# A change to a kernel

A Trainium2 kernel in raw Bass. Each change is traced through the code before it is run; then its result is given, and at the end why.

## The inputs

From the reference program:

~~~python
kernel_name = 'mk_gps_d1_gnn_r8_7c1fde'
~~~

The reference program's inputs, by name, type and shape:

~~~text
x: float32 [2500, 512]
src: int32 [40000]
dst: int32 [40000]
edge_type_10: int32 [40000]
edge_weight: float32 [40000]
L0_gnn_Wq: float32 [2, 512, 512]
L0_gnn_bq: float32 [2, 512]
L0_gnn_Wk: float32 [2, 512, 512]
L0_gnn_bk: float32 [2, 512]
L0_gnn_Wv: float32 [2, 512, 512]
L0_gnn_bv: float32 [2, 512]
L0_gnn_Ws: float32 [2, 512, 512]
L0_gnn_bs: float32 [2, 512]
L0_gnn_W1: float32 [512, 1024]
L0_gnn_b1: float32 [1024]
L0_gnn_W2: float32 [1024, 512]
L0_gnn_b2: float32 [512]
L0_gnn_ln_g: float32 [512]
L0_gnn_ln_b: float32 [512]
L0_mix_W_in: float32 [512, 512]
L0_mix_b_in: float32 [512]
L0_mix_Wq: float32 [64, 32]
L0_mix_Wk: float32 [64, 32]
L0_mix_Wv: float32 [64, 64]
L0_mix_W_out: float32 [512, 512]
L0_mix_b_out: float32 [512]
L0_ffn_w_gate: float32 [1408, 512]
L0_ffn_w_up: float32 [1408, 512]
L0_ffn_w_down: float32 [512, 1408]
~~~

## The kernel

This version passes the check below. Parts that the changes do not touch are left out, as marked.

~~~python
from contextlib import ExitStack
import concourse.bass as bass
from concourse import mybir
P = 128
N = 2500
C = 512
KC = C // P
H = 8
D = C // H
E = 40000
LAYERS = 2
NT = -(-N // P)
NP = NT * P
LAST = N - (NT - 1) * P
ET = -(-E // P)
EK = -(-ET // P)
CH = 16
G = -(-(ET + NT - 1) // CH)
SLOTS = CH * G
RUN = G * P
USED = ET + NT - 1
# ... lines 22 to 25 left out
NODES = GN * P
NEG = -1e30
EPS = 1e-5
F1 = 2 * C
FFN = 1408
FK = FFN // P
SL = 32
# ... lines 33 to 38 stand in the diff
I32 = mybir.dt.int32
ALU = mybir.AluOpType
# ... lines 41 to 50 left out
    def sb(self, name, shape, dt=F32):
        return self.stack.enter_context(self.nc.sbuf_tensor(f"{self.prefix}_{name}", shape, dt))
    def ps(self, name, shape, dt=F32):
        return self.stack.enter_context(self.nc.psum_tensor(f"{self.prefix}_{name}", shape, dt))
    def sem(self, name):
        self.sems.append(self.nc.alloc_semaphore(f"{self.prefix}_{name}"))
        return self.sems[-1]
class Chain:
    def __init__(self, engine, sem, base=0):
        self.engine, self.sem, self.base, self.n = engine, sem, base, 0
    def then(self, ins):
        ins.then_inc(self.sem, 1)
        self.n += 1
    def wait(self):
        self.engine.wait_ge(self.sem, self.base + self.n)
def one(ap):
    return ap.rearrange("p o c -> p (o c)")
def product(pe, out, left, right, start, stop):
    for n, (i, j) in enumerate(((0, 1), (1, 0), (0, 0))):
        last = pe.matmul(out, left[i], right[j], start=start and n == 0, stop=stop and n == 2)
# ... lines 71 to 82 left out
def make_constants(nc, mem, T):
    T["ident"] = mem.sb("ident", [P, P])
    T["identb"] = mem.sb("identb", [P, P], BF16)
    T["lane"] = mem.sb("lane", [P, P])
# ... lines 87 to 90 left out
    T["part"] = mem.sb("part", [P, 1])
    T["minus_part"] = mem.sb("minus_part", [P, 1])
    ident, identb, lane, laneb = T["ident"], T["identb"], T["lane"], T["laneb"]
    with ExitStack() as stack:
        m = Memory(nc, stack, "const")
        flip = m.ps("flip", [H, P])
        zeroed, built, masks, flipped, done = (m.sem(x) for x in ("zeroed", "built", "masks", "flipped", "done"))
        with nc.Block() as block:
# ... lines 99 to 111 left out
            def _(vec):
                vec.wait_ge(built, 2)
                vec.tensor_copy(identb[:], ident[:]).then_inc(done, 1)
                vec.tensor_copy(laneb[:], lane[:]).then_inc(done, 1)
                vec.tensor_reduce(T["head_of"][:], ident[:].rearrange("p (c h) -> p h c", h=H), AX.X,
                                  ALU.add).then_inc(masks, 1)
                vec.tensor_reduce(T["chunk_of"][:], ident[:].rearrange("p (c h) -> p c h", h=H), AX.X,
                                  ALU.add).then_inc(masks, 1)
                vec.wait_ge(flipped, 1)
                vec.tensor_copy(T["of_head"][:], flip[:]).then_inc(done, 1)
            @block.tensor
# ... lines 123 to 128 stand in the diff
    T["tile_of"], T["k_arrival"], T["v_arrival"] = (numbers[r:r + 32, :] for r in (0, 32, 64))
    T["local"] = mem.sb("local", [P, SLOTS + U // 2])
# ... lines 131 to 139 stand in the diff
        m = Memory(nc, stack, "disorder")
        R, W = 125, E // 125
        here = m.sb("here", [R, W], I32)
        after = m.sb("after", [R, W], I32)
        down = m.sb("down", [R, W])
# ... lines 145 to 147 left out
        landed, filled, steps, counted, summed = (m.sem(s) for s in ("landed", "filled", "steps", "counted", "summed"))
# ... lines 149 to 176 left out
    with ExitStack() as stack:
# ... lines 178 to 183 left out
        tiles = m.sb("tiles", [P, 2, ET], I32)
        key = m.sb("key", [P, ET])
        before = m.sb("before", [P, P])
# ... lines 187 to 262 left out
def index_edges(nc, a, T, ordered):
    with ExitStack() as stack:
        m = Memory(nc, stack, "index")
        raw = m.sb("raw", [P, 2, EK, P], I32)
        rows = m.sb("rows", [P, 2, EK, P])
# ... lines 268 to 280 left out
        slot = m.sb("slot", [P, SLOTS])
        part = m.sb("part", [P, 1])
# ... lines 283 to 292 left out
        okh = m.sb("okh", [P, SLOTS])
# ... lines 294 to 299 stand in the diff
        psb = m.ps("psb", [P, NT])
# ... lines 301 to 311 left out
            = (m.sem(x) for x in ("landed", "filled", "built", "steps", "counted", "summed", "picked", "placed",
                                  "spread", "turned", "ends", "ends_sum"))
# ... lines 314 to 317 left out
        with nc.Block() as block:
# ... lines 319 to 328 left out
            def _(sp):
                sp.wait_ge(filled, 2)
                whole = (EK - 1) * P * P
                def load(k, edges):
                    sp.dma_start(raw[:, k, 0:EK - 1, :],
                                 edges[0:whole].rearrange("(k p e) -> p k e", p=P, e=P)).then_inc(landed, 16)
                    sp.dma_start(raw[0:full, k, EK - 1, :],
                                 edges[whole:whole + full * P].rearrange("(p e) -> p e", e=P)).then_inc(landed, 16)
                    sp.dma_start(raw[full:full + 1, k, EK - 1, 0:rest],
                                 edges[E - rest:E].rearrange("(p e) -> p e", p=1)).then_inc(landed, 16)
# ... lines 339 to 344 left out
                        load(k, a[name])
# ... lines 346 to 352 stand in the diff
                vec.wait_ge(landed, 96)
                c.then(vec.tensor_scalar(rows[:, 0], raw[:, 0], 1.0, None, ALU.add))
                c.then(vec.tensor_copy(rows[:, 1], raw[:, 1]))
# ... lines 356 to 390 left out
                ident = T["ident"][0:NT, 0:NT]
# ... lines 392 to 405 left out
                for r, first in (("k_arrival", 1), ("v_arrival", V_FIRST)):
                    at = slice(32, 64) if first == 1 else slice(64, 96)
# ... lines 408 to 421 left out
                c.then(vec.tensor_tensor(T["local"][:, 0:SLOTS], dst[:], step[:], ALU.add))
                c.wait()
                vec.nop().then_inc(localised, 1)
                c.then(vec.tensor_scalar(okl[:], T["local"][:, 0:SLOTS], 0.0, None, ALU.is_ge))
                c.then(vec.tensor_scalar(okh[:], T["local"][:, 0:SLOTS], float(P), None, ALU.is_lt))
# ... lines 427 to 437 left out
                vec.nop().then_inc(spread_done, 1)
# ... lines 439 to 441 left out
                for n, (g, k) in enumerate(flip_groups):
# ... lines 443 to 459 stand in the diff
                c.then(vec.tensor_tensor(neq[:], endv[:].unsqueeze(2).to_broadcast([H, 2 * CH, 2 * CH]),
                                         endv[:].unsqueeze(1).to_broadcast([H, 2 * CH, 2 * CH]), ALU.not_equal))
                c.wait()
                c.then(vec.tensor_scalar(T["linked"][:], neq[:], NEG, None, ALU.mult))
# ... lines 464 to 495 left out
def normalise_project(nc, a, T, xn_dram, k_dram, v_dram, base_dram, ternary):
    with ExitStack() as stack:
        layer, XB = 0, 3
        m = Memory(nc, stack, f"proj{layer}")
        names = ("s", "k", "v", "q")
        RAW = 4
        S_, K_, V_, Q_ = range(4)
        raw = m.sb("raw", [P, RAW, C])
        w = m.sb("w", [P, 2, 4 * KC, C], F32R)
        bias = m.sb("bias", [P, 4, C])
        x = m.sb("x", [P, XB, C])
# ... lines 507 to 513 stand in the diff
        bias_in = m.sem("bias_in")
# ... lines 515 to 520 left out
        turned, xT_ready, projected, ready, split, rounded, biased = (
            m.sem(s) for s in ("turned", "xT_ready", "projected", "ready", "split", "rounded", "biased"))
        qp = T["q_parts"]
        UNITS = 3 * FK
        quant = raw[:].rearrange("p r (c e) -> p r c e", e=P)
# ... lines 526 to 532 stand in the diff
        unit_out = [m.sem(f"unit_out{b}") for b in range(RAW)]
        (sized, signed, plain, sizing, halved, chosen, unit_turned, taken, rests, rest_out) = (
            m.sem(n) for n in ("sized", "signed", "plain", "sizing", "halved", "chosen", "unit_turned", "taken", "rests",
# ... lines 536 to 541 left out
        def scale_of(u):
            f, kind = divmod(u, 3)
            return ternary["means"][:, kind, f * KC:(f + 1) * KC] if kind < 2 else down_scale[:, f, :]
        with nc.Block() as block:
            @block.sync
            def _(sp):
# ... lines 548 to 573 left out
                def store_unit(u):
                    f, kind = divmod(u, 3)
                    sp.wait_ge(taken, u + 1)
                    at = slice(f * P, (f + 1) * P)
# ... lines 578 to 646 left out
            def _(act):
# ... lines 648 to 672 left out
                def take(u):
                    act.wait_ge(unit_turned, u + 1)
                    act.copy(mag[:, u % RAW], psW[u % 2][:]).then_inc(taken, 1)
                ln.root(act, 0)
                ln.root(act, 1)
                for i in range(4 * KC):
                    act.wait_ge(w_in[i % RAW], i // RAW * 16 + 16)
# ... lines 680 to 704 stand in the diff
                    act.dma_start(k_dram[i * P:(i + 1) * P, :], out[:, i % 2, K_ - 1, :]).then_inc(kv_out[i % 2], 16)
                    for u in units(i):
# ... lines 707 to 714 stand in the diff
            def _(vec):
# ... lines 716 to 722 left out
                def low(i):
                    vec.wait_ge(xT_high, i + 1)
                    vec.tensor_tensor(xT[:, i % 2, 1].rearrange("p k n -> p (k n)"), psT[i % 2][:],
                                      xT[:, i % 2, 0].rearrange("p k n -> p (k n)").bitcast(F32),
                                      ALU.subtract).then_inc(xT_ready, 1)
                sizes = Chain(vec, sizing)
                def size_up(u):
# ... lines 730 to 743 stand in the diff
                    if kind == 2:
# ... lines 745 to 747 left out
                        vec.tensor_tensor(rest[:], psW[u % 2][:], mag[:, u % RAW].bitcast(F32), ALU.subtract
# ... lines 749 to 751 left out
                for i in range(4 * KC):
                    vec.wait_ge(w_highs, i + 1)
                    vec.tensor_tensor(w[:, 1, i, :], raw[:, i % RAW, :], w[:, 0, i, :].bitcast(F32),
                                      ALU.subtract).then_inc(w_lows, 1)
# ... lines 756 to 765 stand in the diff
                    if j == S_:
                        vec.wait_ge(biased, i + 1)
                        vec.tensor_tensor(enc[:, b, :], psP[j][:], enc[:, b, :], ALU.add).then_inc(ready, 1)
# ... lines 769 to 786 stand in the diff
                        size_up(u)
                    add(i, V_)
                    for u in units(i):
                        choose(u)
# ... lines 791 to 798 stand in the diff
                pool.wait_ge(bias_in, 16 * 4)
                for i in range(NT):
# ... lines 801 to 803 left out
                    pool.tensor_tensor(enc[:, i % 2, :], x[:, i % XB, :], bias[:, S_, :], ALU.add).then_inc(biased, 1)
                    if i == NT - 1 - XB:
                        pool.wait_ge(turned, i + 1)
# ... lines 807 to 809 left out
def combine_project(nc, a, T, agg_dram, enc_dram, k_dram, v_dram, base_dram):
    with ExitStack() as stack:
        layer, XB = 1, 3
        m = Memory(nc, stack, f"proj{layer}")
        names = ("s", "k", "v", "q")
        RAW = 4
        S_, K_, V_, Q_ = range(4)
        raw = m.sb("raw", [P, RAW, C])
        w = m.sb("w", [P, 2, 4 * KC, C], F32R)
        bias = m.sb("bias", [P, 4, C])
        x = m.sb("x", [P, XB, C])
        agg = m.sb("agg", [P, XB, AW])
# ... lines 822 to 828 stand in the diff
        bias_in = m.sem("bias_in")
        w_highs, w_lows, xT_high = (m.sem(s) for s in ("w_highs", "w_lows", "xT_high"))
        x_in = [m.sem(f"x_in{b}") for b in range(XB)]
        enc_in = [m.sem(f"enc_in{b}") for b in range(2)]
# ... lines 833 to 840 stand in the diff
            def _(sp):
                def load(i):
                    sp.dma_start(agg[:, i % XB, :], agg_dram[i * P:(i + 1) * P, :]).then_inc(x_in[i % XB], 16)
# ... lines 844 to 892 left out
            def _(act):
                def high(i):
                    act.wait_ge(turned, i + 1)
                    act.copy(xT[:, i % 2, 0].rearrange("p k n -> p (k n)"), psT[i % 2][:]).then_inc(xT_high, 1)
                for i in range(4 * KC):
                    act.wait_ge(w_in[i % RAW], i // RAW * 16 + 16)
                    act.copy(w[:, 0, i, :], raw[:, i % RAW, :]).then_inc(w_highs, 1)
                    if i == KC - 1:
                        high(0)
                for i in range(NT):
                    if i + 1 < NT:
                        high(i + 1)
# ... lines 905 to 910 stand in the diff
            def _(vec):
                def combine_tile(i):
                    c = Chain(vec, steps, i * 3)
                    vec.wait_ge(x_in[i % XB], i // XB * 32 + 32)
                    at = agg[:, i % XB, 0:C].rearrange("p (h d) -> p h d", h=H)
# ... lines 916 to 923 left out
                    vec.tensor_tensor(x[:, i % XB, :], x[:, i % XB, :], agg[:, i % XB, 0:C], ALU.add
                                      ).then_inc(combined, 1)
                def low(i):
                    vec.wait_ge(xT_high, i + 1)
# ... lines 928 to 933 stand in the diff
                    vec.wait_ge(w_highs, i + 1)
                    vec.tensor_tensor(w[:, 1, i, :], raw[:, i % RAW, :], w[:, 0, i, :].bitcast(F32),
                                      ALU.subtract).then_inc(w_lows, 1)
# ... lines 937 to 939 left out
                for i in range(NT):
                    b = i % 2
                    if i + 1 < NT:
# ... lines 943 to 948 stand in the diff
                            vec.wait_ge(biased, i + 1)
                            vec.tensor_tensor(enc[:, b, :], psP[j][:], enc[:, b, :], ALU.add).then_inc(ready, 1)
# ... lines 951 to 967 stand in the diff
                for i in range(NT):
                    pool.wait_ge(enc_in[i % 2], i // 2 * 16 + 16)
                    pool.tensor_tensor(enc[:, i % 2, :], enc[:, i % 2, :], bias[:, S_, :], ALU.add).then_inc(biased, 1)
def node_tiles(nc, engine, T, slot, n):
    return nc.values_load_multi_w_load_instructions(T["tile_of"][0:1, bass.ds(slot, n)], engines=[engine.engine],
                                                    min_val=0, max_val=NT - 1)[1]
# ... lines 974 to 981 stand in the diff
        B, R = 4, 8
        AB = 4
# ... lines 984 to 1009 stand in the diff
        pse, psb = psQ[2][0:H, 0:2 * CH], psQ[2][:, 2 * CH:4 * CH]
        wt = psQ[3][:, 0:16 * H].rearrange("p (s u h) -> p s u h", s=2, h=H)
        lane = psQ[3][:, 16 * H:16 * H + P]
        landed = [m.sem(f"landed{u}") for u in range(NB)]
        rows_in = [m.sem(f"rows_in{half}") for half in range(2)]
        started, hotT_ready, queried, multiplied, reduced, distant, padded = (
            m.sem(x) for x in ("started", "hotT_ready", "queried", "multiplied", "reduced", "distant", "padded"))
        nearby, turned, in_rows, steps, ends_done, ends_in, best_done, best_out, ready, exped, returned, stored = (
            m.sem(x) for x in ("nearby", "turned", "in_rows", "steps", "ends_done", "ends_in", "best_done", "best_out",
                               "ready", "exped", "returned", "stored"))
        laned, staged, hots, beside, weighted, summed, blank, evicted, kept = (
            m.sem(x) for x in ("laned", "staged", "hots", "beside", "weighted", "summed", "blank", "evicted", "kept"))
        agg_out = [m.sem(f"agg_out{b}") for b in range(AB)]
        k_arrived, v_arrived = m.sem("k_arrived"), m.sem("v_arrived")
        local = T["local"]
# ... lines 1025 to 1028 left out
        with nc.Block() as block:
            @block.sync
            def _(sp):
                def arrive(n, signal):
                    sp.wait_ge(landed[(n + 1) % NB], n // NB * 16 + 16 if (n + 1) % NB else (n + 1) // NB * 16)
                    sp.sem_inc(signal, 1)
                BLOCKS = -(-USED // PER_ROWS)
                for k in range(BLOCKS):
                    n = min(PER_ROWS, USED - k * PER_ROWS)
                    if k >= 2:
                        sp.wait_ge(hotT_ready, (k - 1) * (PER_ROWS // B))
# ... lines 1040 to 1045 stand in the diff
                sp.wait_ge(stored, len(parts))
                sp.sem_inc(v_arrived, V_FIRST - 1)
                for t in range(ET):
# ... lines 1049 to 1055 stand in the diff
                for t in range(ET):
                    if t >= NB:
                        pool.wait_ge(multiplied, t - NB + NT + 1)
                        pool.sem_inc(started, 1)
                    gather(t, k_dram, t)
                for t in range(ET):
                    n = ET + t
                    if t < NB:
                        pool.wait_ge(multiplied, min(n - NB + NT + 1, USED))
                    else:
                        pool.wait_ge(weighted, t - NB + NT + 1)
                    pool.sem_inc(started, 1)
# ... lines 1068 to 1100 stand in the diff
                                    ).then_inc(in_rows, 1)
                vec.wait_ge(in_rows, len(parts))
                c.then(vec.tensor_tensor_scan(run, same[:, 0:RUN], rows, NEG, ALU.add, ALU.max))
# ... lines 1104 to 1111 left out
                vec.tensor_copy(lane, T["lane"][:]).then_inc(laned, 1)
# ... lines 1113 to 1118 left out
                c.then(vec.tensor_tensor(back[:], psb.rearrange("p (e c) -> p e c", e=2),
                                         T["chunk_of"][:].unsqueeze(1).to_broadcast([P, 2, CH]), ALU.mult))
# ... lines 1121 to 1130 stand in the diff
                    s = slice(g * P, (g + k) * P)
                    vec.tensor_tensor(rows[:, s], rows[:, s], top[:, s], ALU.subtract).then_inc(ready, 1)
                for n, (g, k) in enumerate(parts):
                    vec.wait_ge(returned, n + 1)
                    vec.tensor_copy(by_g[:, g:g + k], pst[n % 2][:, 0:k, :].rearrange("p k (c h) -> p k c h", c=CH)
# ... lines 1136 to 1142 stand in the diff
                            vec.wait_ge(weighted, s - 8)
# ... lines 1144 to 1166 stand in the diff
                    k, at = divmod(j * B, PER_ROWS)
                    if at == 0:
                        act.wait_ge(rows_in[k % 2], k // 2 * 16 + 16)
                    act.activation(apart[:, j % 2, :], rows_at[k % 2][:, at * P:at * P + B * P], ACT.Abs,
                                   bias=T["minus_part"][:, 0:1]).then_inc(distant, 1)
                    if j >= 2:
                        act.wait_ge(queried, j * B - B)
# ... lines 1174 to 1185 left out
                act.wait_ge(blank, 1)
                act.sem_inc(evicted, 2)
                for d in range(NT):
                    full = act.value_load(T["full_at"][0:1, d:d + 1], min_val=1, max_val=SLOTS + 1)
                    act.wait_ge(summed, full if d < NT - 1 else USED + 1)
                    if d >= AB:
                        act.wait_ge(agg_out[d % AB], d // AB * 16)
# ... lines 1193 to 1219 stand in the diff
                    pe.wait_ge(nearby, n + 1)
                    if n >= 2:
                        pe.wait_ge(in_rows, n - 1)
# ... lines 1223 to 1228 stand in the diff
                pe.wait_ge(best_done, 1)
                pe.matmul(psb, T["of_head"][:], best[:], start=True, stop=True).then_inc(best_out, 1)
                for n, (g, k) in enumerate(parts):
# ... lines 1232 to 1236 left out
                    for j in range(k):
                        last = pe.transpose(pst[n % 2][:, j, :], rows[:, (g + j) * P:(g + j + 1) * P], T["ident"][:])
                    last.then_inc(returned, 1)
                for s in range(USED):
# ... lines 1241 to 1247 stand in the diff
                    for e, (lo, hi) in enumerate(halves):
                        last = pe.matmul(psA[:, bass.ds(d % 2, 1), e, 0:hi - lo].rearrange("p o w -> p (o w)"),
                                         hot[:, s % R, :], wv[:, s % R, lo:hi], start=False, stop=True,
                                         skip_group_check=True)
                    last.then_inc(summed, 1)
# ... lines 1253 to 1265 left out
    def stats(self, vec, row, turn=0):
# ... lines 1267 to 1277 left out
    def scale(self, vec, turn=0):
# ... lines 1279 to 1289 left out
            last = pe.transpose(psT[n % 2][:, k, :], tile[:, n, k * P:(k + 1) * P], T["ident"][:])
# ... lines 1291 to 1295 left out
        RAW = 4
# ... lines 1297 to 1550 left out
def combine_and_project_slices(nc, a, T, xn_dram, agg_dram, base_dram, y_dram, qT, folded):
    with ExitStack() as stack:
# ... lines 1553 to 1564 left out
        qsum = m.sb("qsum", [P, GN * H])
# ... lines 1566 to 1576 left out
        psQ = [m.ps(f"psQ{i}", [P, KC, 4 * D]) for i in range(2)]
# ... lines 1578 to 1582 left out
        agg = m.sb("agg", [P, GN, AW])
# ... lines 1584 to 1596 left out
        with nc.Block() as block:
# ... lines 1598 to 1785 left out
            def _(vec):
# ... lines 1787 to 1815 left out
                def combine(g, n):
                    at = agg[:, n, 0:C].rearrange("p (h d) -> p h d", h=H)
# ... lines 1818 to 1863 left out
                    vec.tensor_scalar(kdiag[:, e, :], T["ident"][:], ktop[:, e:e + 1], None, ALU.mult
                                      ).then_inc(s["ktopped"], 1)
# ... lines 1866 to 1886 left out
def gated_ffn(nc, a, T, ternary, x3_dram, y3_dram, out):
    with ExitStack() as stack:
        m = Memory(nc, stack, "ffn")
        W = {"gateT": m.sb("gateT", [P, KC, FFN], F32R), "upT": m.sb("upT", [P, KC, FFN], F32R),
# ... lines 1891 to 1901 left out
        psP = [m.ps(f"psP{i}", [P, NODES]) for i in range(KC)]
# ... lines 1903 to 1913 left out
        with nc.Block() as block:
            @block.sync
            def _(sp):
                sp.dma_start(y[:], rows_of(y3_dram, 0)).then_inc(y_in, 16)
                for f in range(FK):
                    at = slice(f * P, (f + 1) * P)
# ... lines 1920 to 2040 left out
            def _(vec):
# ... lines 2042 to 2047 left out
                def add(g, f, j):
                    s = (g * FK + f) * 2 + j
                    for k in range(2, KC):
                        half = sums[:, f % 2, j, k - 2, :]
# ... lines 2052 to 2090 left out
def gps_layer(nc, a, out):
    with ExitStack() as whole:
        kept = Memory(nc, whole, "kept")
        T = {}
        xn, k, v, base, y1, x3, y3 = (nc.dram_tensor(n, (NP, C), F32).ap() for n in (
            "xn_rows", "k_rows", "v_rows", "base_rows", "y1_rows", "x3_rows", "y3_rows"))
        agg_rows = nc.dram_tensor("agg_rows", (NP, AW), F32).ap()
        ternary = {"means": kept.sb("means", [P, 2, FK * KC]),
                   "rows": [nc.dram_tensor(n, (FFN, C if n != "down_rows" else 2 * C), F32).ap()
                            for n in ("gate_rows", "up_rows", "down_rows")]}
        make_constants(nc, kept, T)
        with ExitStack() as edges:
            share_edges(nc, Memory(nc, edges, "edges"), T)
            ordered = [nc.dram_tensor(n, (ET * P, 1), I32).ap() for n in ("ordered_dst", "ordered_src")]
            order_edges(nc, a, T, ordered)
            index_edges(nc, a, T, ordered)
# ... lines 2107 to 2121 stand in the diff
            folded = m.sb("folded", [P, 2, C])
            combine_and_project_slices(nc, a, T, xn, agg_rows, base, y1, qT, folded)
# ... lines 2124 to 2140 left out
~~~

## The check

Each version is built for the chip and then run in the instruction-level simulator with its race detector on. The run must end, and the outputs must be finite and agree with the reference within bounds. A version can fail by a data race, a semaphore race, a deadlock, NaN or inf, wrong values, a read of memory that it has not written, or a refusal by the build. The simulator fills memory that was never written with NaN and refuses most reads of bytes that still belong to an earlier tile.

## Change 1, to the kernel above

~~~diff
--- before.py
+++ after.py
@@ -33,6 +33,7 @@
 NB = 32
 V_FIRST = ET % NB + 1
 AW = C + H
+MASKS = 3 * RUN + 2
 F32 = mybir.dt.float32
 BF16 = mybir.dt.bfloat16
 F32R = mybir.dt.float32r
@@ -123,6 +124,8 @@
             def _(pe):
                 pe.wait_ge(masks, 2)
                 pe.transpose(flip[:], T["head_of"][:], ident[:]).then_inc(flipped, 1)
+def mask_parts(masks):
+    return masks[:, 0:RUN + 1], masks[:, RUN + 2:2 * RUN + 2], masks[:, 2 * RUN + 2:MASKS]
 def share_edges(nc, mem, T):
     T["full_at"] = mem.sb("full_at", [P, NT], I32)
     numbers = mem.sb("numbers", [P, SLOTS], I32)
@@ -131,9 +134,7 @@
     T["disorder"] = mem.sb("disorder", [P, 1], I32)
     T["local_rows"] = nc.dram_tensor("local_rows", (SLOTS, P), BF16).ap()
     T["src"] = mem.sb("src", [P, ET], I32)
-    T["same"] = mem.sb("same", [P, RUN + 1], BF16)
-    T["first"] = mem.sb("first", [P, RUN], BF16)
-    T["last"] = mem.sb("last", [P, RUN], BF16)
+    T["mask_rows"] = nc.dram_tensor("mask_rows", (P, MASKS), BF16).ap()
     T["linked"] = mem.sb("linked", [H, 2 * CH, 2 * CH], BF16)
 def order_edges(nc, a, T, ordered):
     with ExitStack() as stack:
@@ -294,6 +295,8 @@
         spread = m.sb("spread", [P, RUN])
         seg = m.sb("seg", [P, RUN])
         diff = m.sb("diff", [P, RUN])
+        masks = m.sb("masks", [P, MASKS], BF16)
+        masked, masks_out = m.sem("masked"), m.sem("masks_out")
         ends = m.sb("ends", [P, 2, CH])
         endv = m.sb("endv", [H, 2 * CH])
         neq = m.sb("neq", [H, 2 * CH, 2 * CH])
@@ -346,7 +349,10 @@
                 sp.wait_ge(kept_rows, len(blocks))
                 for b, n in blocks:
                     sp.dma_start(T["local_rows"][b * P:b * P + n, :], local_rows[0:n, b, :]).then_inc(rows_out, 16)
+                sp.wait_ge(masked, 1)
+                sp.dma_start(T["mask_rows"], masks[:]).then_inc(masks_out, 16)
                 sp.wait_ge(rows_out, 16 * len(blocks))
+                sp.wait_ge(masks_out, 16)
             @block.vector
             def _(vec):
                 c = Chain(vec, step_done)
@@ -443,17 +449,19 @@
                     vec.wait_ge(turned, n + 1)
                     vec.tensor_copy(seg[:, g * P:(g + k) * P], pst[n % 2][:, 0:k * P]).then_inc(copied, 1)
                 vec.wait_ge(copied, len(flip_groups))
-                same, first, last = T["same"], T["first"], T["last"]
+                same, first, last = mask_parts(masks)
                 c.then(vec.memset(same[:, 0:1], NEG))
-                c.then(vec.memset(same[:, RUN:RUN + 1], NEG))
+                c.then(vec.memset(masks[:, RUN:RUN + 2], NEG))
                 c.then(vec.tensor_tensor(diff[:, 1:RUN], seg[:, 1:RUN], seg[:, 0:RUN - 1], ALU.not_equal))
-                c.then(vec.tensor_scalar(first[:], seg[:], seg[:, 0:1], NEG, ALU.not_equal, ALU.mult))
-                c.then(vec.tensor_scalar(last[:], seg[:], seg[:, RUN - 1:RUN], NEG, ALU.not_equal, ALU.mult))
+                c.then(vec.tensor_scalar(first, seg[:], seg[:, 0:1], NEG, ALU.not_equal, ALU.mult))
+                c.then(vec.tensor_scalar(last, seg[:], seg[:, RUN - 1:RUN], NEG, ALU.not_equal, ALU.mult))
                 c.then(vec.tensor_scalar(ends[:, 0, :], T["chunk_of"][:], seg[:, 0:1], None, ALU.mult))
                 c.then(vec.tensor_scalar(ends[:, 1, :], T["chunk_of"][:], seg[:, RUN - 1:RUN], None, ALU.mult))
                 c.wait()
                 vec.nop().then_inc(ends_done, 1)
                 c.then(vec.tensor_scalar(same[:, 1:RUN], diff[:, 1:RUN], NEG, None, ALU.mult))
+                c.wait()
+                vec.nop().then_inc(masked, 1)
                 vec.wait_ge(ends_sum, 1)
                 c.then(vec.tensor_copy(endv[:], pse[:]))
                 c.wait()
@@ -507,7 +515,8 @@
         ln = LayerNorm(nc, m, 1)
         enc = m.sb("enc", [P, 2, C])
         xT = m.sb("xT", [P, 2, 2, KC, P], F32R)
-        out = m.sb("out", [P, 2, 3, C])
+        out = m.sb("out", [P, 2, 2, C])
+        qsum = m.sb("qsum", [P, C])
         psT = [m.ps(f"psT{i}", [P, KC * P]) for i in range(2)]
         psP = [m.ps(f"psP{i}", [P, C]) for i in range(4)]
         w_in = [m.sem(f"w_in{i}") for i in range(RAW)]
@@ -526,7 +535,7 @@
         mag = m.sb("mag", [P, RAW, KC, P], F32R)
         rest = m.sb("rest", [P, KC, P], F32R)
         sums = m.sb("sums", [P, UNITS, KC])
-        half = m.sb("half", [P, UNITS, KC])
+        half = m.sb("half", [P, 8, KC])
         down_scale = m.sb("down_scale", [P, FK, KC])
         psW = [m.ps(f"psW{i}", [P, KC, P]) for i in range(2)]
         unit_in = [m.sem(f"unit_in{b}") for b in range(RAW)]
@@ -680,25 +689,18 @@
                     act.copy(w[:, 0, i, :], raw[:, i % RAW, :]).then_inc(w_highs, 1)
                     if i == KC - 1:
                         high(0)
-                def q_part(i, k):
-                    if k:
-                        act.wait_ge(split, i * 2 + k)
-                    else:
-                        act.wait_ge(ready, i * 4 + Q_ + 1)
-                    act.copy(qp[:, k, i, :], out[:, i % 2, Q_ - 1, :]).then_inc(rounded, 1)
+                def q_part(i):
+                    act.wait_ge(ready, i * 4 + Q_ + 1)
+                    act.copy(qp[:, 0, i, :], qsum[:]).then_inc(rounded, 1)
                 for i in range(NT):
                     if i + 1 < NT:
                         high(i + 1)
                     if i:
-                        q_part(i - 1, 0)
+                        q_part(i - 1)
                     if i + 2 < NT:
                         ln.root(act, i + 2)
-                    if i:
-                        q_part(i - 1, 1)
                     for u in units(i):
                         size(u)
-                    if i:
-                        q_part(i - 1, 2)
                     for u in units(i - 1):
                         take(u)
                     act.wait_ge(ready, i * 4 + K_ + 1)
@@ -707,8 +709,7 @@
                         sign(u)
                     act.wait_ge(ready, i * 4 + V_ + 1)
                     act.dma_start(v_dram[i * P:(i + 1) * P, :], out[:, i % 2, V_ - 1, :]).then_inc(kv_out[i % 2], 16)
-                for k in range(3):
-                    q_part(NT - 1, k)
+                q_part(NT - 1)
                 for b in range(2):
                     act.wait_ge(kv_out[b], 32 * (NT // 2))
             @block.vector
@@ -730,14 +731,16 @@
                     vec.wait_ge(sized, (u + 1) * KC)
                     sizes.then(vec.tensor_scalar(scale_of(u), sums[:, u, :], 1.0 / P, EPS, ALU.mult, ALU.add))
                     sizes.wait()
-                    vec.tensor_scalar(half[:, u, :], scale_of(u), 0.5, None, ALU.mult).then_inc(halved, 1)
+                    if u >= 8:
+                        vec.wait_ge(chosen, u - 7)
+                    vec.tensor_scalar(half[:, u % 8, :], scale_of(u), 0.5, None, ALU.mult).then_inc(halved, 1)
                 def choose(u):
                     vec.wait_ge(halved, u + 1)
                     vec.wait_ge(signed, u + 1)
                     for c in range(KC):
                         last = vec.scalar_tensor_tensor(
                             out=quant[:, u % RAW, c, :], in0=mag[:, u % RAW, c, :].bitcast(F32),
-                            scalar=half[:, u, c:c + 1], in1=quant[:, u % RAW, c, :], op0=ALU.is_gt, op1=ALU.mult)
+                            scalar=half[:, u % 8, c:c + 1], in1=quant[:, u % RAW, c, :], op0=ALU.is_gt, op1=ALU.mult)
                     last.then_inc(chosen, 1)
                 def low_unit(u):
                     f, kind = divmod(u, 3)
@@ -756,10 +759,10 @@
                     if i == KC - 1:
                         low(0)
                 vec.wait_ge(bias_in, 16 * 4)
-                def q_less(i, k):
-                    q = out[:, i % 2, Q_ - 1, :]
-                    vec.wait_ge(rounded, i * 3 + k + 1)
-                    vec.tensor_tensor(q, q, qp[:, k, i, :], ALU.subtract).then_inc(split, 1)
+                def q_less(i):
+                    vec.wait_ge(rounded, i + 1)
+                    vec.tensor_tensor(qp[:, 1, i, :], qsum[:], qp[:, 0, i, :].bitcast(F32),
+                                      ALU.subtract).then_inc(split, 1)
                 def add(i, j):
                     b = i % 2
                     vec.wait_ge(projected, i * 4 + j + 1)
@@ -769,18 +772,17 @@
                         return
                     if i >= 2 and j == K_:
                         vec.wait_ge(kv_out[b], i // 2 * 32)
-                    if i >= 2 and j == Q_:
-                        vec.wait_ge(rounded, (i - 1) * 3)
-                    vec.tensor_tensor(out[:, b, j - 1, :], psP[j][:], bias[:, j, :], ALU.add).then_inc(ready, 1)
+                    if i and j == Q_:
+                        vec.wait_ge(split, i)
+                    into = qsum[:] if j == Q_ else out[:, b, j - 1, :]
+                    vec.tensor_tensor(into, psP[j][:], bias[:, j, :], ALU.add).then_inc(ready, 1)
                 for i in range(NT):
                     if i + 1 < NT:
                         low(i + 1)
-                    if i:
-                        q_less(i - 1, 0)
                     if i + 2 < NT:
                         normalise(i + 2)
                     if i:
-                        q_less(i - 1, 1)
+                        q_less(i - 1)
                     add(i, S_)
                     add(i, K_)
                     for u in units(i):
@@ -791,8 +793,7 @@
                     for u in units(i - 1):
                         low_unit(u)
                     add(i, Q_)
-                for k in range(2):
-                    q_less(NT - 1, k)
+                q_less(NT - 1)
             @block.gpsimd
             def _(pool):
                 ln.set_eps(pool)
@@ -822,7 +823,8 @@
         den = m.sb("den", [P, H])
         enc = m.sb("enc", [P, 2, C])
         xT = m.sb("xT", [P, 2, 2, KC, P], F32R)
-        out = m.sb("out", [P, 2, 3, C])
+        out = m.sb("out", [P, 2, 2, C])
+        qsum = m.sb("qsum", [P, C])
         psT = [m.ps(f"psT{i}", [P, KC * P]) for i in range(2)]
         psP = [m.ps(f"psP{i}", [P, C]) for i in range(4)]
         w_in = [m.sem(f"w_in{i}") for i in range(RAW)]
@@ -833,8 +835,8 @@
         combined, steps = m.sem("combined"), m.sem("steps")
         kv_out = [m.sem(f"kv_out{b}") for b in range(2)]
         base_out = [m.sem(f"base_out{b}") for b in range(2)]
-        turned, xT_ready, projected, ready, split, biased = (
-            m.sem(s) for s in ("turned", "xT_ready", "projected", "ready", "split", "biased"))
+        turned, xT_ready, projected, ready, rounded, split, biased = (
+            m.sem(s) for s in ("turned", "xT_ready", "projected", "ready", "rounded", "split", "biased"))
         qp = T["q_parts"]
         with nc.Block() as block:
             @block.sync
@@ -905,6 +907,8 @@
                     for j, dram in ((K_, k_dram), (V_, v_dram)):
                         act.wait_ge(ready, i * 4 + j + 1)
                         act.dma_start(dram[i * P:(i + 1) * P, :], out[:, i % 2, j - 1, :]).then_inc(kv_out[i % 2], 16)
+                    act.wait_ge(ready, i * 4 + Q_ + 1)
+                    act.copy(qp[:, 0, i, :], qsum[:]).then_inc(rounded, 1)
                 for b in range(2):
                     act.wait_ge(kv_out[b], 32 * (NT // 2))
             @block.vector
@@ -928,6 +932,10 @@
                     vec.tensor_tensor(xT[:, i % 2, 1].rearrange("p k n -> p (k n)"), psT[i % 2][:],
                                       xT[:, i % 2, 0].rearrange("p k n -> p (k n)").bitcast(F32),
                                       ALU.subtract).then_inc(xT_ready, 1)
+                def q_less(i):
+                    vec.wait_ge(rounded, i + 1)
+                    vec.tensor_tensor(qp[:, 1, i, :], qsum[:], qp[:, 0, i, :].bitcast(F32),
+                                      ALU.subtract).then_inc(split, 1)
                 combine_tile(0)
                 combine_tile(1)
                 for i in range(4 * KC):
@@ -943,6 +951,8 @@
                         low(i + 1)
                     if i + 2 < NT:
                         combine_tile(i + 2)
+                    if i:
+                        q_less(i - 1)
                     for j in range(4):
                         vec.wait_ge(projected, i * 4 + j + 1)
                         if j == S_:
@@ -951,17 +961,11 @@
                             continue
                         if i >= 2 and j == K_:
                             vec.wait_ge(kv_out[b], i // 2 * 32)
-                        vec.tensor_tensor(out[:, b, j - 1, :], psP[j][:], bias[:, j, :], ALU.add).then_inc(ready, 1)
-                    c = Chain(vec, split, i * 5)
-                    q = out[:, b, Q_ - 1, :]
-                    part = [qp[:, k, i, :] for k in range(3)]
-                    vec.wait_ge(ready, i * 4 + Q_ + 1)
-                    for k in range(2):
-                        c.then(vec.tensor_scalar(part[k], q, 1.0, None, ALU.mult))
-                        c.wait()
-                        c.then(vec.tensor_tensor(q, q, part[k], ALU.subtract))
-                        c.wait()
-                    c.then(vec.tensor_scalar(part[2], q, 1.0, None, ALU.mult))
+                        if i and j == Q_:
+                            vec.wait_ge(split, i)
+                        into = qsum[:] if j == Q_ else out[:, b, j - 1, :]
+                        vec.tensor_tensor(into, psP[j][:], bias[:, j, :], ALU.add).then_inc(ready, 1)
+                q_less(NT - 1)
             @block.gpsimd
             def _(pool):
                 pool.wait_ge(bias_in, 16 * 4)
@@ -974,8 +978,6 @@
 def slot_numbers(nc, engine, numbers, slot, n, first):
     return nc.values_load_multi_w_load_instructions(numbers[0:1, bass.ds(slot, n)], engines=[engine.engine],
                                                     min_val=first, max_val=first + ET - 1)[1]
-def slot_number(engine, numbers, slot, first):
-    return engine.value_load(numbers[0:1, slot:slot + 1], min_val=first, max_val=first + ET - 1)
 def edge_attention(nc, a, T, layer, k_dram, v_dram, agg_dram, q_space, y_space, scores):
     with ExitStack() as stack:
         m = Memory(nc, stack, f"edge{layer}")
@@ -984,26 +986,33 @@
         BATCHES = USED // B
         PER_ROWS = 8
         ring = m.sb("ring", [P, NB, C])
-        hot = m.sb("hot", [P, R, P])
-        zeros = m.sb("zeros", [P, 2, C // 2 + H])
+        masks = m.sb("masks", [P, MASKS], BF16)
+        masks_in = m.sem("masks_in")
         ends = m.sb("ends", [P, 2, CH])
         best = m.sb("best", [H, 2 * CH])
         back = m.sb("back", [P, 2, CH])
         shared = m.sb("shared", [P, 2])
         qp = T["q_parts"]
-        prod = y_space[:, 0:3 * B * C].rearrange("p (i c) -> p i c", c=C)
-        cut = 3 * B * C
+        prod = y_space[:, 0:2 * B * C].rearrange("p (i c) -> p i c", c=C)
+        cut = 2 * B * C
         row_bytes = PER_ROWS * P // 2
         rows_at = [y_space[:, cut + k * row_bytes:cut + (k + 1) * row_bytes].bitcast(BF16) for k in range(2)]
         cut += 2 * row_bytes
-        hotT = [y_space[:, cut + k * B * P // 2:cut + (k + 1) * B * P // 2].bitcast(BF16) for k in range(2)]
-        cut += B * P
+        hotT_rows = m.sb("hotT", [P, 2, B * P], F32R)
+        hotT = [hotT_rows[:, k, :] for k in range(2)]
         apart = y_space[:, cut:cut + B * P].bitcast(BF16).rearrange("p (k e) -> p k e", k=2)
-        agg = y_space[:, 0:AB * AW].rearrange("p (t w) -> p t w", w=AW)
         pair = y_space[0:H, 0:4 * CH * CH].rearrange("p (a b) -> p a b", a=2 * CH)
         near, rows, run, top = (q_space[:, k * RUN:(k + 1) * RUN] for k in range(4))
         near = near.rearrange("p (g e) -> p g e", e=P)
-        wv = q_space[:, 4 * RUN:4 * RUN + R * AW].rearrange("p (r w) -> p r w", w=AW)
+        cut = 4 * RUN
+        wv = q_space[:, cut:cut + R * AW].rearrange("p (r w) -> p r w", w=AW)
+        cut += R * AW
+        agg = q_space[:, cut:cut + AB * AW].rearrange("p (t w) -> p t w", w=AW)
+        cut += AB * AW
+        hot = q_space[:, cut:cut + R * P].rearrange("p (r e) -> p r e", e=P)
+        cut += R * P
+        zeros = q_space[:, cut:cut + 2 * (C // 2 + H)].rearrange("p (e w) -> p e w", e=2)
+        cut += 2 * (C // 2 + H)
         psQ = [m.ps(f"psQ{i}", [P, C]) for i in range(B)]
         psA = m.ps("psA", [P, 2, 2, C])
         pst = [psQ[i][:].rearrange("p (k e) -> p k e", e=P) for i in range(2)]
@@ -1040,6 +1049,8 @@
                     sp.dma_start(rows_at[k % 2][:, 0:n * P].rearrange("p (u e) -> p u e", u=n),
                                  T["local_rows"][k * PER_ROWS:k * PER_ROWS + n, :].partition_broadcast(P)
                                  ).then_inc(rows_in[k % 2], 16)
+                    if k == 2:
+                        sp.dma_start(masks[:], T["mask_rows"]).then_inc(masks_in, 16)
                     if k:
                         for t in range((k - 1) * PER_ROWS, min(k * PER_ROWS, ET) if k < BLOCKS - 1 else ET):
                             arrive(t, k_arrived)
@@ -1049,7 +1060,12 @@
                     arrive(ET + t, v_arrived)
             @block.gpsimd
             def _(pool):
+                FLIGHT = 3
                 def gather(n, rows, t):
+                    if n >= FLIGHT:
+                        old = n - FLIGHT
+                        pool.wait_ge(landed[(old + 1) % NB],
+                                     old // NB * 16 + 16 if (old + 1) % NB else (old + 1) // NB * 16)
                     pool.indirect_dma_start(ring[:, (n + 1) % NB, :], None, rows,
                                             bass.IndirectOffsetOnAxis(ap=T["src"][:, t:t + 1], axis=0)
                                             ).then_inc(landed[(n + 1) % NB], 16)
@@ -1068,33 +1084,35 @@
                     gather(n, v_dram, t)
             @block.vector
             def _(vec):
-                vec.memset(zeros[:], 0.0).then_inc(blank, 1)
                 vec.memset(scores[:, USED * H:], 0.0).then_inc(padded, 1)
                 def reduce(j):
                     vec.wait_ge(multiplied, j * B + B)
-                    at = j * B % (3 * B)
+                    at = j * B % (2 * B)
                     vec.tensor_reduce(scores[:, j * B * H:(j + 1) * B * H],
                                       prod[:, at:at + B, :].rearrange("p i (h d) -> p i h d", h=H), AX.X,
                                       ALU.add).then_inc(reduced, 1)
                 arrivals = slot_numbers(nc, vec, T["k_arrival"], 0, B, 1)
                 for j in range(BATCHES):
                     arrived = arrivals
-                    if j >= 3:
-                        vec.wait_ge(reduced, j - 2)
+                    if j >= 2:
+                        vec.wait_ge(reduced, j - 1)
                     vec.wait_ge(k_arrived, arrived[B - 1])
                     for i in range(B):
                         s = j * B + i
+                        if j and i == B // 2:
+                            reduce(j - 1)
                         vec.wait_ge(queried, s + 1)
-                        vec.tensor_tensor(prod[:, s % (3 * B), :], psQ[i][:],
+                        vec.tensor_tensor(prod[:, s % (2 * B), :], psQ[i][:],
                                           one(ring[:, bass.ds(arrived[i] % NB, 1), :]),
                                           ALU.mult).then_inc(multiplied, 1)
                     if j < BATCHES - 1:
                         arrivals = slot_numbers(nc, vec, T["k_arrival"], (j + 1) * B, B, 1)
-                    if j:
-                        reduce(j - 1)
                 reduce(BATCHES - 1)
+                vec.wait_ge(queried, USED)
+                vec.memset(zeros, 0.0).then_inc(blank, 1)
                 c = Chain(vec, steps)
-                same, first, last = T["same"], T["first"], T["last"]
+                vec.wait_ge(masks_in, 16)
+                same, first, last = mask_parts(masks)
                 for n, (g, k) in enumerate(parts):
                     vec.wait_ge(turned, n + 1)
                     vec.tensor_copy(rows[:, g * P:(g + k) * P], pst[n % 2][:, 0:k, :].rearrange("p k e -> p (k e)")
@@ -1121,10 +1139,10 @@
                 c.wait()
                 c.then(vec.tensor_reduce(shared[:], back[:], AX.X, ALU.add))
                 c.wait()
-                c.then(vec.scalar_tensor_tensor(out=top, in0=first[:], scalar=shared[:, 0:1], in1=top,
+                c.then(vec.scalar_tensor_tensor(out=top, in0=first, scalar=shared[:, 0:1], in1=top,
                                                 op0=ALU.add, op1=ALU.max))
                 c.wait()
-                c.then(vec.scalar_tensor_tensor(out=top, in0=last[:], scalar=shared[:, 1:2], in1=top,
+                c.then(vec.scalar_tensor_tensor(out=top, in0=last, scalar=shared[:, 1:2], in1=top,
                                                 op0=ALU.add, op1=ALU.max))
                 c.wait()
                 for n, (g, k) in enumerate(parts):
@@ -1136,7 +1154,7 @@
                                     ).then_inc(stored, 1)
                 vec.wait_ge(stored, len(parts))
                 vec.wait_ge(laned, 1)
-                arrival = slot_number(vec, T["v_arrival"], 0, V_FIRST)
+                arrivals = slot_numbers(nc, vec, T["v_arrival"], 0, B, V_FIRST)
                 for s in range(USED):
                     if s % 8 == 0:
                         if s >= 16:
@@ -1144,23 +1162,25 @@
                         end = min(s + 8, USED)
                         vec.tensor_scalar(wt[:, s // 8 % 2, 0:end - s, :], weights[:, s:end, :], 1.0, None, ALU.mult
                                           ).then_inc(staged, 1)
-                    if s >= R:
-                        vec.wait_ge(summed, s - R + 2)
-                    vec.tensor_scalar(hot[:, s % R, :], lane, local[:, s:s + 1], None, ALU.is_equal).then_inc(hots, 1)
                     if s % B == 0:
                         if s >= R:
                             vec.wait_ge(summed, s + B + 1 - R)
+                        vec.tensor_tensor(hot[:, s % R:s % R + B, :], lane.unsqueeze(1).to_broadcast([P, B, P]),
+                                          local[:, s:s + B].unsqueeze(2).to_broadcast([P, B, P]), ALU.is_equal
+                                          ).then_inc(hots, 1)
                         vec.tensor_scalar(wv[:, s % R:s % R + B, C:AW], weights[:, s:s + B, :], 1.0, None, ALU.mult
                                           ).then_inc(beside, 1)
                     if s % 8 == 0:
                         vec.wait_ge(staged, s // 8 + 1)
-                    vec.wait_ge(v_arrived, arrival)
+                    if s % B == 0:
+                        arrived = arrivals
+                    vec.wait_ge(v_arrived, arrived[s % B])
                     vec.tensor_tensor(wv[:, s % R, 0:C].rearrange("p (h d) -> p h d", h=H),
-                                      ring[:, bass.ds(arrival % NB, 1), :].rearrange("p o (h d) -> p (o h) d", h=H),
+                                      ring[:, bass.ds(arrived[s % B] % NB, 1), :].rearrange("p o (h d) -> p (o h) d", h=H),
                                       wt[:, s // 8 % 2, s % 8, :].unsqueeze(2).to_broadcast([P, H, D]),
                                       ALU.mult).then_inc(weighted, 1)
-                    if s + 1 < USED:
-                        arrival = slot_number(vec, T["v_arrival"], s + 1, V_FIRST)
+                    if s % B == B - 1 and s + 1 < USED:
+                        arrivals = slot_numbers(nc, vec, T["v_arrival"], s + 1, B, V_FIRST)
             @block.scalar
             def _(act):
                 for j in range(BATCHES):
@@ -1193,27 +1213,21 @@
                     for e, (lo, hi) in enumerate(halves):
                         act.copy(agg[:, d % AB, lo:hi], psA[:, d % 2, e, 0:hi - lo]).then_inc(kept, 1)
                     act.wait_ge(kept, 2 * d + 2)
-                    act.copy(psA[:, d % 2, :, 0:C // 2 + H], zeros[:]).then_inc(evicted, 1)
+                    act.copy(psA[:, d % 2, :, 0:C // 2 + H], zeros).then_inc(evicted, 1)
                     act.dma_start(agg_dram[d * P:(d + 1) * P, :], agg[:, d % AB, :]).then_inc(agg_out[d % AB], 16)
                 for b in range(AB):
                     act.wait_ge(agg_out[b], 16 * (NT // AB))
             @block.tensor
             def _(pe):
-                pe.wait_ge(blank, 1)
-                for bank in range(2):
-                    for e in range(2):
-                        last = pe.matmul(psA[:, bank, e, 0:C // 2 + H], T["ident"][:], zeros[:, e, :], start=True,
-                                         stop=True)
-                last.then_inc(summed, 1)
                 for j in range(BATCHES):
                     tiles = node_tiles(nc, pe, T, j * B, B)
                     pe.wait_ge(hotT_ready, j + 1)
                     for i in range(B):
                         if j:
                             pe.wait_ge(multiplied, j * B + i - B + 1)
-                        for k in range(3):
+                        for k in (1, 0):
                             last = pe.matmul(psQ[i][:], hotT[j % 2][:, i * P:(i + 1) * P],
-                                             one(qp[:, k, bass.ds(tiles[i], 1), :]), start=(k == 0), stop=(k == 2))
+                                             one(qp[:, k, bass.ds(tiles[i], 1), :]), start=(k == 1), stop=(k == 0))
                         last.then_inc(queried, 1)
                 pe.wait_ge(multiplied, USED)
                 for n, (g, k) in enumerate(parts):
@@ -1223,6 +1237,12 @@
                     for j in range(k):
                         last = pe.transpose(pst[n % 2][:, j, :], near[:, g + j, :], T["ident"][:])
                     last.then_inc(turned, 1)
+                pe.wait_ge(blank, 1)
+                for bank in range(2):
+                    for e in range(2):
+                        last = pe.matmul(psA[:, bank, e, 0:C // 2 + H], T["ident"][:], zeros[:, e, :], start=True,
+                                         stop=True)
+                last.then_inc(summed, 1)
                 pe.wait_ge(ends_done, 1)
                 pe.matmul(pse, T["head_of"][:], ends[:].rearrange("p e c -> p (e c)"), start=True,
                           stop=True).then_inc(ends_in, 1)
@@ -1241,7 +1261,7 @@
                     if s % B == 0:
                         tiles = node_tiles(nc, pe, T, s, B)
                     d = tiles[s % B]
-                    pe.wait_ge(hots, s + 1)
+                    pe.wait_ge(hots, s // B + 1)
                     pe.wait_ge(beside, s // B + 1)
                     pe.wait_ge(weighted, s + 1)
                     pe.wait_ge(evicted, d + 1)
@@ -2107,15 +2127,15 @@
             for layer in range(LAYERS):
                 with ExitStack() as stack:
                     m = Memory(nc, stack, f"layer{layer}")
-                    q_space = m.sb("q_space", [P, 3 * NT * C // 2])
-                    T["q_parts"] = q_space[:].bitcast(BF16).rearrange("p (k t c) -> p k t c", k=3, t=NT)
+                    q_space = m.sb("q_space", [P, 2 * NT * C], F32R)
+                    T["q_parts"] = q_space[:].rearrange("p (k t c) -> p k t c", k=2, t=NT)
                     if layer:
                         combine_project(nc, a, T, agg_rows, xn, k, v, base)
                     else:
                         normalise_project(nc, a, T, xn, k, v, base, ternary)
-                    y_space = m.sb("y_space", [P, NT * AW])
+                    y_space = m.sb("y_space", [P, 11 * C])
                     scores = m.sb("scores", [P, SLOTS * H])
-                    edge_attention(nc, a, T, layer, k, v, agg_rows, q_space, y_space, scores)
+                    edge_attention(nc, a, T, layer, k, v, agg_rows, q_space[:].bitcast(F32), y_space, scores)
         with ExitStack() as stack:
             m = Memory(nc, stack, "mix")
             qT = m.sb("qT", [P, 2, NP])
~~~

### Trace

1. The hunks in diff order.
 - `MASKS`, `mask_parts`, `T["mask_rows"]`: same/first/last leave SBUF for DRAM.
 - `index_edges`: one `masks` tile, semaphores `masked` and `masks_out`, a DMA out.
 - `normalise_project`: `out` has two slots, a single `qsum`, `half` is a ring of 8, q is split into two F32R parts.
 - `combine_project`: the same split, with ScalarE rounding.
 - `edge_attention`: `masks` loaded at k == 2; `prod` has two batches; `hotT` becomes F32R; `agg`, `hot`, `zeros` move into `q_space`; `FLIGHT = 3`; the psA clearing moves later; `hot` is built four slots at a time; v arrivals load in fours.
 - `gps_layer`: `q_space` is 2·NT·C F32R, `y_space` is 11·C.

2. Constants: NT = 20, ET = 313, USED = 332, G = 21, SLOTS = 336, RUN = 2688, MASKS = 8066, AW = 520, V_FIRST = 26. `mask_parts` gives columns 0:2689, 2690:5378 and 5378:8066. The memset of `masks[:, RUN:RUN + 2]` writes 2688 and 2689, column 0 has its own memset, and `same[:, 1:RUN]` writes the rest. Every byte is written before the DMA. The order is `c.wait()`, a nop raising `masked`, SP's `wait_ge(masked, 1)`, and SP's `wait_ge(masks_out, 16)` before its program ends.

3. Does waiting on `masked` close a cycle? VectorE raises it before `vec.wait_ge(ends_sum, 1)`, and SP's row stores precede it. Nothing printed makes VectorE wait on `rows_out`. No cycle appears.

4. Layer 0 q split. `add(i, Q_)` writes `qsum` and raises `ready` to 4i+4. ScalarE's `q_part(i)` waits for that, copies into `qp[:, 0, i, :]` and raises `rounded` to i+1. `q_less(i)` waits for i+1 and raises `split` to i+1. The next write, `add(i + 1, Q_)`, waits `split` ≥ i+1, after both readers of tile i. For i = 0 no wait is needed. At i = 19, `q_part(19)` and `q_less(19)` follow the loops. For deadlock at i = 1: ScalarE does high(2), q_part(0), root(3); VectorE does low(2), normalise(3), q_less(0). low(2) needs high(2) and q_less(0) needs q_part(0), which are earlier steps of ScalarE; normalise(3) and root(3) hand over to each other in turn (statistics, root, scale).

5. `out[:, i % 2, K_ - 1]` and `[V_ - 1]` are slots 0 and 1, inside the new size. The `kv_out` wait at K_ still guards them.

6. `half`: `size_up(u)` waits `chosen` ≥ u−7, so choose(u−8) has finished. There are 33 units over 20 tiles, and `choose` runs in the tile whose `size_up` it follows, so a handful of units lie between. The definition of `units` is left out; anything near two per tile cannot block.

7. Layer 1: ScalarE's copy waits `ready` ≥ 4i+4 at the end of its trip i. VectorE in trip i+1 does low(i+2), needing high(i+2) from ScalarE's trip i+1, which needs only VectorE's trip i. `q_less(i)` then precedes the Q_ write guarded by `split` ≥ i+1. Closed.

8. Space in the attention block: +20480 `q_space`, −19072 `y_space`, +4096 `hotT`, −4096 `hot`, −2112 `zeros`; the masks only move. The net is a decrease.

9. Space in layer 0's projection. Printed tiles: raw 8192, w 65536, bias 8192, x 6144, enc 4096, xT 8192, out 8192, qsum 2048, mag 8192, rest 2048, sums 528, half 128, down_scale 176, which makes 121664. With `q_space` 81920 that is 203584. The kept tiles whose sizes can be read or inferred come to about 8576 (`linked` 2048, `numbers` and `local` 1344 each, `src` 1252, lanes and identities 1536, the rest small). About 212160 stands against about 208 KiB (about 212,800), which the Trainium skill's SBUF page gives as usable. `LayerNorm`'s tiles and `U` are left out, so roughly 650 bytes must hold them. The net growth over the passing code is about 1.9 KiB. The total cannot be completed; nothing printed exceeds the limit.

10. `y_space`: prod 4096, rows 1024, apart 512, in all 5632 = 11·512 exactly. `q_space`: 10752 + 4160 + 2080 + 1024 + 528 = 18544 of 20480.

11. Do the overlays overwrite `qp` early? `zeros` (18016 to 18544) lies in part 1 of `qp`. VectorE has `vec.wait_ge(queried, USED)` before the memset, and `hot` and `wv` writes come later on VectorE. `agg` is written by ScalarE after `summed`, which follows `blank`. All follow the last query matmul.

12. The moved psA clearing: PE raises `turned` for all parts first, then waits `blank`; VectorE raises `blank` before waiting `turned`. No cycle. The two memory groups psA and psQ fill four banks each, so no bank is shared.

13. `prod`: batch j writes half j % 2 after `reduced` ≥ j−1. reduce(j−2) ran in batch j−1 at i == 2, giving exactly j−1. At j = 2, reduce(0) was issued in batch 1. At j = 82 it needs 81, raised in batch 81. The reduce at i == 2 waits `multiplied` ≥ 4j, already issued, and reads the other half.

14. `FLIGHT`: n = 3 waits gather 0, landed[1] ≥ 16. For old = 31, slot 0, 32 // 32·16 = 16; old = 32 uses slot 1 and 32. The semaphore of a slot moves again only 32 gathers later. Pool waits only on its own earlier DMAs, so no cycle arises.

15. Query matmuls: hotT F32R [128,128] against qp F32R [128,512], start at k == 1, stop at k == 0; one bank. Both parts are written for all tiles. The one-hot is exact, and high plus residual keeps the value close, so a wrong value is unlikely. ScalarE's write of `hotT` is in left-out lines.

16. `hot`: lane in PSUM is one tensor input and `local` in SBUF the other, within the PSUM page's limit of one PSUM tensor input for VectorE. Reuse at s = 8 waits `summed` ≥ 5, meaning the clearing plus slots 0 to 3. At s = 328 it needs 325, slots up to 323, exactly the previous owners of these four places. This also covers `wv` at s+1 to s+3, so the removed per-slot wait costs nothing. PE waits `hots` ≥ s // B + 1.

17. v arrivals: the last load covers 328:332, within 336; `arrived` is taken at s % 4 == 0 after the load at the preceding s. Ring place (26+t) % 32 equals (ET+t+1) % 32.

18. `masks` in attention: the SP DMA at k == 2, VectorE's `wait_ge(masks_in, 16)` before `same` is read. Closed.

19. No ordering fault was found. The riskiest new access is `zeros` inside the live `qp` space, closed by `vec.wait_ge(queried, USED)`. The remaining doubt is the tight SBUF total of step 9 with unseen tiles. The forecast is a pass.

Verdict before the run: it passes the check (chance of passing: 80 in 100).

### Result

The version passed the check. It also gave the right result on a Trainium2 chip.

## Why change 1 passed

A near version read memory that it had not written, or went out of bounds:

~~~text
RuntimeError: Attempt to read data for sbuf tensor index_masks (id: 68) accessed memory that's partially uninitialized
~~~

From that version to this one:

~~~diff
--- before.py
+++ after.py
@@ -31,5 +31,5 @@
 FK = FFN // P
 SL = 32
-NB = 2
+NB = 32
 V_FIRST = ET % NB + 1
 AW = C + H
@@ -452,5 +452,5 @@
                 same, first, last = mask_parts(masks)
                 c.then(vec.memset(same[:, 0:1], NEG))
-                c.then(vec.memset(same[:, RUN:RUN + 1], NEG))
+                c.then(vec.memset(masks[:, RUN:RUN + 2], NEG))
                 c.then(vec.tensor_tensor(diff[:, 1:RUN], seg[:, 1:RUN], seg[:, 0:RUN - 1], ALU.not_equal))
                 c.then(vec.tensor_scalar(first, seg[:], seg[:, 0:1], NEG, ALU.not_equal, ALU.mult))
@@ -994,5 +994,4 @@
         shared = m.sb("shared", [P, 2])
         qp = T["q_parts"]
-        q_space = m.sb('aggs', [P, RUN+R*AW+AB*AW+R*P+2*(C//2+H)])[:]
         prod = y_space[:, 0:2 * B * C].rearrange("p (i c) -> p i c", c=C)
         cut = 2 * B * C
@@ -1000,11 +999,11 @@
         rows_at = [y_space[:, cut + k * row_bytes:cut + (k + 1) * row_bytes].bitcast(BF16) for k in range(2)]
         cut += 2 * row_bytes
-        hotT_ = m.sb('hotT_', [P,2,B*P], F32R); hotT = [hotT_[:, k, :] for k in range(2)]
-        cut += 2 * B * P
+        hotT_rows = m.sb("hotT", [P, 2, B * P], F32R)
+        hotT = [hotT_rows[:, k, :] for k in range(2)]
         apart = y_space[:, cut:cut + B * P].bitcast(BF16).rearrange("p (k e) -> p k e", k=2)
         pair = y_space[0:H, 0:4 * CH * CH].rearrange("p (a b) -> p a b", a=2 * CH)
-        near, rows, run, top = (q_space[:, 0:RUN] for k in range(4))
+        near, rows, run, top = (q_space[:, k * RUN:(k + 1) * RUN] for k in range(4))
         near = near.rearrange("p (g e) -> p g e", e=P)
-        cut = RUN
+        cut = 4 * RUN
         wv = q_space[:, cut:cut + R * AW].rearrange("p (r w) -> p r w", w=AW)
         cut += R * AW
@@ -2135,5 +2134,5 @@
                     else:
                         normalise_project(nc, a, T, xn, k, v, base, ternary)
-                    y_space = m.sb("y_space", [P, 13 * C])
+                    y_space = m.sb("y_space", [P, 11 * C])
                     scores = m.sb("scores", [P, SLOTS * H])
                     edge_attention(nc, a, T, layer, k, v, agg_rows, q_space[:].bitcast(F32), y_space, scores)
~~~

`masks` is one SBUF tile of MASKS = 3·2688 + 2 = 8066 columns, and SP sends all of it to DRAM with `sp.dma_start(T["mask_rows"], masks[:])`. `mask_parts` covers only 0:2689, 2690:5378 and 5378:8066. Column 2689 belongs to none of the three, so no mask computation writes it.

In this version `vec.memset(masks[:, RUN:RUN + 2], NEG)` writes 2688 and 2689. With column 0, `same[:, 1:RUN]`, `first` and `last`, every column is written before `c.wait()` and the nop that raises `masked`, on which SP waits.

The near version has `vec.memset(same[:, RUN:RUN + 1], NEG)`, which writes 2688 alone. Its message says a read of `index_masks` met memory that is "partially uninitialized". It names the tensor, not the instruction; the whole-tile DMA is the likely reader, since it is the printed read that includes column 2689.

The rule comes from the check and the message: the simulator refuses a DMA's read of unwritten SBUF bytes, used later or not. Column 2689 lies outside every view that attention takes from its copy, so the gap alone would change no number. The other lines that differ do not touch `index_masks`, but they are not sound either: the near version's `near`, `rows`, `run` and `top` are all `q_space[:, 0:RUN]`, so its subtraction of `top` from `rows` would take a span from itself.

The trace in hindsight. Step 2 decided it: "The memset of `masks[:, RUN:RUN + 2]` writes 2688 and 2689", and the column ranges recount exactly. Step 19 ranked `zeros` as riskiest and did not single out the gap column.

One false sentence, step 14: "Pool waits only on its own earlier DMAs". Pool also has `pool.wait_ge(multiplied, ...)` and `pool.wait_ge(weighted, ...)` before its gathers; only the added wait is on its own DMAs.

Step 6 guesses the definition of `units`. Steps 4 and 7 lean partly on unseen PE and LayerNorm lines, step 15 on the unseen write of `hotT`. Step 11 leaves out `near`, whose writer is not printed. Step 9's total, 212160 plus unseen tiles, stayed open; the pass settles that it fits the build.

To carry over. When separate tiles are packed into one tile with a padding column and the whole tile is then sent by DMA, add up the columns that each write covers and check that the padding is written too.
